# Group norm, depthwise and pointwise convolution, GELU, directional differences, residual sum

A Trainium2 kernel in raw Bass, and a series of changes to it. Each change is traced through the code, then its result is given.

The kernel walks the images two per body and each image in seven tiles of eight rows, with `xpad` holding two padded images. ScalarE measures and normalises the next image, starts the depthwise convolution in PSUM, applies GELU and applies scale and bias to the maps. TensorE makes the pointwise maps into three rotating PSUM groups, and VectorE runs the convolution taps, the group statistics and the products of maps with difference fields. GpSimd forms the scales, the difference fields, the low halves of split operands and most of the sums, and sends the sums, except those of the last image's last tile, with accumulating DMAs onto a copy of `x` in `out`. Apart from the matmuls of one accumulation group, hand-overs, also between two instructions of one engine, go through counting semaphores, and most thresholds in the bodies are computed from the step and unit numbers.

## The inputs

The reference program's inputs, by name, type and shape:

~~~text
x: float32 [16, 256, 56, 56]
L0_conv_dw_weight: float32 [256, 1, 3, 3]
L0_conv_pw_weight: float32 [2048, 256]
L0_conv_pw_bias: float32 [2048]
~~~

## The kernel

This version passes the check below.

~~~python
import concourse.bass as bass
from concourse import mybir
from contextlib import ExitStack
import itertools
def preact_directional_conv(nc, x, pw_t, pw_b, dw, out):
    F32, F32R = mybir.dt.float32, mybir.dt.float32r
    ALU, ACT, AX = mybir.AluOpType, mybir.ActivationFunctionType, mybir.AxisListType
    P = 128
    B, C, H, W = x.shape
    HALVES = C // P
    DIRS = 8
    ROWS = 8
    TILES = H // ROWS
    PX = ROWS * W
    HP, WP = H + 2, W + 2
    TR = ROWS + 2
    PLANE = HP * WP
    GROUP = 8
    EPS = 1e-5
    STEPS = 2 * TILES
    BODIES = B // 2
    BANK = 512
    SLICES = 2
    SROWS = H // SLICES
    UP, DOWN, NEG = 0, 4, slice(1, 4)
    PAIRS = ((1, 5), (2, 6), (3, 7), (0, 4))
    GX_ROW = (1, 0, 2)
    NP = len(PAIRS)
    UNITS = HALVES * NP
    TAPS = 9
    CENTER = TAPS // 2
    TAPS_DVE = tuple(t for t in range(TAPS) if t != CENTER)
    NT = len(TAPS_DVE)
    CSTEPS = TILES
    SINGLE = CSTEPS - 1
    XROWS = 2 * TR
    H_SLOT = (0, 1, 2, 3, 0, 1, 2, 3, 1, 0, 2, 1, 3, 2)
    H_SLOTS = 4
    FIELD_AT = (0, 1, 2, 0, 1, 2, 0, 2, 0, 1, 2, 0, 1, 2)
    FIELD_FRESH = (0, 3, 6, 7, 8, 11)
    GXR, GXW = 3 * ROWS + 2, W + 1
    GYR, GYW = 3 * ROWS + 1, W
    assert len(FIELD_AT) == STEPS == len(H_SLOT)
    MAP_GROUPS = 3
    CONV_BANK = 2 * MAP_GROUPS
    x_src = x.rearrange("b (g p) h w -> b g p h w", p=P)
    out_dst = out.rearrange("b (g p) h w -> b p g (h w)", p=P)
    x_all, out_all = x.rearrange("b c h w -> b c (h w)"), out.rearrange("b c h w -> b c (h w)")
    ctx = ExitStack()
    with ctx:
        def sb(name, shape, dt=F32):
            return ctx.enter_context(nc.sbuf_tensor(name, shape, dt))
        def sem(name):
            return ctx.enter_context(nc.semaphore(name))
        def window(base, dims):
            return bass.AP(base.tensor, base.offset, [list(base.ap[0])] + [list(d) for d in dims])
        xpad_t = [sb(f"xpad{i}", [P, HALVES * PLANE]) for i in range(2)]
        xpad = [t[:].rearrange("p (g r c) -> p g r c", g=HALVES, c=WP) for t in xpad_t]
        xn = [sb(f"xn{i}", [P, XROWS, WP]) for i in range(2)]
        hid = sb("hid", [P, 2, PX])
        hhi = sb("hhi", [P, H_SLOTS, 2, PX], F32R)
        hlo = sb("hlo", [P, H_SLOTS, 2, PX], F32R)
        PAIR_SUMS = HALVES * 2 * 2 * PX
        sums_t = sb("acc", [P, 2 * PAIR_SUMS + PAIR_SUMS // 2])
        acc = [sums_t[:, i * PAIR_SUMS:(i + 1) * PAIR_SUMS].rearrange("p (g s t x) -> p g s t x", g=HALVES, s=2, t=2)
               for i in range(2)]
        acc.append(sums_t[:, 2 * PAIR_SUMS:].rearrange("p (g s t x) -> p g s t x", g=HALVES, s=2, t=1))
        products = sb("products", [P, 5, 2, PX])
        GX_ALL = HALVES * GXR * GXW
        fields = sb("fields", [P, GX_ALL + HALVES * GYR * GYW])
        gx = fields[:, 0:GX_ALL].rearrange("p (g r c) -> p g r c", g=HALVES, c=GXW)
        gy = fields[:, GX_ALL:].rearrange("p (g r c) -> p g r c", g=HALVES, c=GYW)
        first = sums_t[:, 0:HALVES * H * W]
        first = first.rearrange("p (g c r w) -> p g c r w", g=HALVES, c=SLICES, w=W)
        w_raw = xpad_t[1][:, 0:HALVES * DIRS * C].rearrange("p (k m) -> p k m", k=HALVES)
        sb("gap", [P, 16])
        w_hi = sb("w_hi", [P, HALVES, DIRS * C], F32R)
        w_lo = sb("w_lo", [P, HALVES, DIRS * C], F32R)
        dw_f = sb("dw_f", [P, HALVES, 9])
        pb_f = sb("pb_f", [P, HALVES, DIRS])
        zeros = sb("zeros", [P, 2, WP])
        neg_half = sb("neg_half", [P, HALVES])
        squares_out = sb("squares_out", [P, SROWS, W], mybir.dt.bfloat16)
        part_sums = sb("part_sums", [P, HALVES, SLICES])
        part_neg = sb("part_neg", [P, HALVES, SLICES])
        part_sq = sb("part_sq", [P, HALVES, SLICES])
        part_var = sb("part_var", [P, HALVES, SLICES])
        moments = sb("moments", [P, 32])
        mom_t = sb("mom_t", [P, 32])
        sums = sb("sums", [P, 4])
        dev_s = sb("dev_s", [P, 32])
        mean_b = sb("mean_b", [P, 32])
        var_eps = sb("var_eps", [P, HALVES])
        rstd = [sb(f"rstd{i}", [P, HALVES]) for i in range(2)]
        shift = [sb(f"shift{i}", [P, HALVES]) for i in range(2)]
        bias = [sb(f"bias{i}", [P, HALVES, DIRS]) for i in range(2)]
        psum = ctx.enter_context(nc.psum_tensor("psum", [P, 8, BANK], F32))
        mean_t, dev_t, devs_t, devs_b = (psum[:, CONV_BANK + i // 2, PX + 32 * (i % 2):PX + 32 * (i % 2 + 1)]
                                         for i in range(4))
        def rows_of(par, g, c):
            return xpad[par][:, g, 1 + c * SROWS:1 + (c + 1) * SROWS, 1:W + 1]
        def conv_of(n, c):
            b = 2 if isinstance(n, int) and c == 1 else CONV_BANK
            return psum[:, b:b + 2, 0:PX]
        def maps(q):
            b = 2 * (q % MAP_GROUPS)
            return psum[:, b:b + 2, 0:PX]
        def unit_map(u, side):
            k, g = divmod(u, HALVES)
            return PAIRS[k][side], g
        def step_of(c):
            ip, s = (c // CSTEPS) % 2, c % CSTEPS
            return ip, s, s % 2, 2 * (s // 2)
        def place_of(n):
            b, t = divmod(n, TILES)
            if t == TILES - 1:
                return b, 2, b, t, 1
            k = b * TPAIRS + t // 2
            return b, k % 2, k // 2, t - t % 2, 2
        def sums_of(n):
            return acc[place_of(n)[1]][:, :, :, n % TILES - place_of(n)[3], :]
        def h_part(h, t, nl, kk):
            base = nl - t
            if t == TILES - 1:
                return h[:, H_SLOT[base + SINGLE], kk, :]
            return h[:, H_SLOT[base + 2 * (t // 2) + kk], t % 2, :]
        weights_in = sem("weights_in")
        small_in = sem("small_in")
        first_in = [[sem(f"first_in{g}{c}") for c in range(SLICES)] for g in range(HALVES)]
        x_in = [[sem(f"x_in{i}{g}") for g in range(HALVES)] for i in range(2)]
        laid = [sem(f"laid{i}") for i in range(2)]
        left_sent = [sem(f"left_sent{i}") for i in range(2)]
        all_sent = [sem(f"all_sent{i}") for i in range(3)]
        consts = sem("consts")
        pb_sum = sem("pb_sum")
        w_sum = sem("w_sum")
        w_hi_s = sem("w_hi_s")
        w_lo_s = sem("w_lo_s")
        first_s = sem("first_s")
        measure = sem("measure")
        stat = sem("stat")
        scales = sem("scales")
        wraps = sem("wraps")
        field_s = sem("field_s")
        xn_s = sem("xn_s")
        start_s = sem("start_s")
        tap_s = sem("tap_s")
        gelu_s = sem("gelu_s")
        hhi_s = sem("hhi_s")
        hlo_s = sem("hlo_s")
        maps_s = sem("maps_s")
        biased_s = sem("biased_s")
        scaled_s = sem("scaled_s")
        prod_s = sem("prod_s")
        added_s = sem("added_s")
        sends = sem("sends")
        fold_s = sem("fold_s")
        last_x = sem("last_x")
        final_s = sem("final_s")
        last_sent = [sem(f"last_sent{g}") for g in range(HALVES)]
        ADDS = NP - 1
        PROD0, ADD0 = UNITS, ADDS
        TPAIRS = TILES // 2
        HALF_STEPS = 2 * SLICES + 2
        MEASURES = HALVES * HALF_STEPS
        STAT = 11
        SCALES = 3
        CONSTS = 5
        PB_SUMS = 5
        FIRST = SLICES + 2 + 2 * (SLICES - 1)
        XN_OF = tuple(2 * HALVES - 1 if s == SINGLE else 2 if s < 2 else 1 for s in range(CSTEPS))
        START_OF = tuple(HALVES if s == SINGLE else 1 for s in range(CSTEPS))
        TAPS_OF = tuple(HALVES * NT if s == SINGLE else NT for s in range(CSTEPS))
        def upto(table, b0, c):
            return b0 * sum(table) + ((c // CSTEPS) * sum(table) + sum(table[:c % CSTEPS]))
        GELU_AT, START_AT, HHI_AT, NORM_AT = 1, 1, 2, 7
        WRAP_AT = (4, 3)
        MEASURE_AT = ((-1, 4), (-1, 6), (-1, 6), (0, 3), (0, 5), (0, 5), (1, 3), (1, 5), (1, 5), (2, 3), (2, 5), (2, 5))
        MEASURE_SECOND = ((0, 3), (0, 4), (0, 5), (0, 6), (1, 3), (1, 4), (1, 5), (1, 6), (2, 2), (2, 3), (2, 4), (2, 5))
        STATS_TILE, SCALES_TILE = 3, 3
        assert len(MEASURE_AT) == MEASURES
        block = ctx.enter_context(nc.Block())
        def run(body):
            for i in range(BODIES):
                body(i * STEPS, i * 2, i == BODIES - 1)
        @block.sync
        def _(sp):
            def load_image(b, par):
                for g in range(HALVES):
                    sp.dma_start(xpad[par][:, g, 1:H + 1, 1:W + 1], x_src[b, g]).then_inc(x_in[par][g], 16)
            for g in range(HALVES):
                for c in range(SLICES):
                    sp.dma_start(first[:, g, c], x_src[0, g, :, c * SROWS:(c + 1) * SROWS, :]).then_inc(
                        first_in[g][c], 16)
            sp.dma_start(dw_f[:], dw.rearrange("(g p) t -> p g t", p=P)).then_inc(small_in, 16)
            sp.dma_start(pb_f[:], pw_b).then_inc(small_in, 16)
            sp.dma_start(w_raw, pw_t.rearrange("(k p) m -> p k m", p=P)).then_inc(weights_in, 16)
            sp.wait_ge(w_lo_s, 1)
            load_image(1, 1)
            def body(n0, b0, last):
                for nl in range(STEPS):
                    t, par = nl % TILES, (nl // TILES) % 2
                    if t == 0:
                        sp.wait_ge(field_s, n0 * 2 + (2 * nl + 4))
                        sp.dma_start(out_all[b0 + par], x_all[b0 + par]).then_inc(laid[par], 16)
                    if t == TILES - 2 and not last:
                        sp.wait_ge(field_s, n0 * 2 + (2 * nl + 4))
                        load_image(b0 + par + 2, par)
            run(body)
            sp.wait_ge(laid[1], 16 * BODIES)
            for g in range(HALVES):
                sp.wait_ge(final_s, g + 1)
                sp.dma_start(out_dst[B - 1, :, g, (TILES - 1) * PX:TILES * PX],
                             products[:, g, 0, :]).then_inc(last_sent[g], 16)
            for g in range(HALVES):
                sp.wait_ge(last_sent[g], 16)
            for i in range(2):
                sp.wait_ge(all_sent[i], 16 * (B * TPAIRS // 2))
            sp.wait_ge(all_sent[2], 16 * (B - 1))
        @block.gpsimd
        def _(pool):
            nc.gpsimd.memset(neg_half[:], -0.5).then_inc(consts, 1)
            nc.gpsimd.memset(zeros[:], 0.0).then_inc(consts, 1)
            nc.gpsimd.memset(moments[:], 0.0).then_inc(consts, 1)
            for i in range(2):
                nc.gpsimd.memset(xn[i][:], 0.0).then_inc(consts, 1)
            pool.sem_inc(added_s, ADD0)
            pool.wait_ge(consts, CONSTS)
            for g in range(HALVES):
                for c in range(SLICES):
                    pool.wait_ge(first_in[g][c], 16)
                    nc.gpsimd.tensor_copy(rows_of(0, g, c), first[:, g, c]).then_inc(x_in[0][g], 16 // SLICES)
            def norm_scales(j, par):
                pool.wait_ge(stat, j * STAT + STAT)
                nc.gpsimd.tensor_tensor(rstd[par][:], var_eps[:], neg_half[:], ALU.pow).then_inc(scales, 1)
                pool.wait_ge(scales, j * SCALES + 1)
                nc.gpsimd.tensor_tensor(shift[par][:], mean_b[:, 0:3:2], rstd[par][:], ALU.mult).then_inc(scales, 1)
                nc.gpsimd.tensor_tensor(bias[par][:], pb_f[:], window(rstd[par][:], [[1, HALVES], [0, DIRS]]),
                                        ALU.mult).then_inc(scales, 1)
            def split_h(n, c):
                pool.wait_ge(hhi_s, n + (c + 1))
                slot = H_SLOT[c % STEPS]
                nc.gpsimd.tensor_tensor(hlo[:, slot], hid[:], hhi[:, slot].bitcast(F32),
                                        ALU.subtract).then_inc(hlo_s, 1)
            def differences(b0, nl, axis):
                t, ip = nl % TILES, (nl // TILES) % 2
                if t == 0 and axis == 0:
                    pool.wait_ge(wraps, b0 * 4 + (nl // TILES) * 4 + 4)
                lo = 0 if nl % STEPS in FIELD_FRESH else 1
                v, r, f = xpad[ip], t * ROWS, FIELD_AT[nl % STEPS] * ROWS
                if axis == 0:
                    nc.gpsimd.tensor_tensor(gx[:, :, f + 2 * lo:f + TR, :], v[:, :, r + 2 * lo:r + TR, 1:WP],
                                            v[:, :, r + 2 * lo:r + TR, 0:WP - 1],
                                            ALU.subtract).then_inc(field_s, 1)
                else:
                    nc.gpsimd.tensor_tensor(gy[:, :, f + lo:f + ROWS + 1, :], v[:, :, r + lo + 1:r + TR, 1:W + 1],
                                            v[:, :, r + lo:r + ROWS + 1, 1:W + 1],
                                            ALU.subtract).then_inc(field_s, 1)
            def add_pair(n0, nl, k):
                pool.wait_ge(prod_s, n0 * UNITS + (nl * UNITS + (k + 1) * HALVES + PROD0))
                if k > 1:
                    pool.wait_ge(added_s, n0 * ADDS + (nl * ADDS + k - 1 + ADD0))
                if k == 1:
                    a, p = sums_of(n0 + nl)[:, 1], products[:, 0]
                else:
                    a = sums_of(n0 + nl).rearrange("p g s x -> p (g s) x")
                    p = products[:, 2 * k - 3:2 * k - 1].rearrange("p g s x -> p (g s) x")
                nc.gpsimd.tensor_tensor(a, a, p, ALU.add).then_inc(added_s, 1)
            def send(n, sign, done):
                b, buf, used, t, width = place_of(n)
                pool.sem_inc(sends, 1)
                pool.dma_start(out_dst[b, :, :, t * PX:(t + width) * PX],
                               acc[buf][:, :, sign].rearrange("p g t x -> p g (t x)"),
                               accum_op=ALU.add).then_inc(done[buf], 16)
            def send_left(n):
                if n % TILES == 1:
                    pool.wait_ge(laid[n // TILES % 2], 16 * (n // TILES // 2 + 1))
                pool.wait_ge(added_s, (n + 1) * ADDS + ADD0)
                send(n, 0, left_sent)
            def send_right(n):
                b, buf, used, t, width = place_of(n)
                pool.wait_ge(left_sent[buf], 16 * (used + 1))
                send(n, 1, all_sent)
            def fold(n):
                pool.wait_ge(added_s, (n + 1) * ADDS + ADD0)
                a = sums_of(n)
                nc.gpsimd.tensor_tensor(a[:, :, 1], a[:, :, 1], a[:, :, 0], ALU.add).then_inc(fold_s, 1)
            def send_folded(n):
                pool.wait_ge(fold_s, n // TILES + 1)
                send(n, 1, all_sent)
            pool.wait_ge(pb_sum, PB_SUMS)
            norm_scales(0, 0)
            pool.wait_ge(w_hi_s, 1)
            nc.gpsimd.tensor_tensor(w_lo[:], w_raw, w_hi[:].bitcast(F32), ALU.subtract).then_inc(w_lo_s, 1)
            pool.wait_ge(first_s, FIRST)
            for axis in range(2):
                differences(0, 0, axis)
            split_h(0, 0)
            split_h(0, 1)
            def body(n0, b0, last):
                for nl in range(STEPS):
                    t, par = nl % TILES, nl // TILES
                    more = lambda k: not (last and nl + k >= STEPS)
                    n = n0 + nl
                    if more(1):
                        differences(b0, nl + 1, 0)
                    if t == 0 and n:
                        send_folded(n - 1)
                    elif t and t % 2 == 0:
                        send_left(n - 1)
                    if more(1):
                        differences(b0, nl + 1, 1)
                    if more(2):
                        split_h(n0, nl + 2)
                    if more(1):
                        add_pair(n0, nl, 1)
                    if t == SCALES_TILE and not (last and par):
                        norm_scales(b0 + par + 1, 1 - par)
                    if more(1):
                        add_pair(n0, nl, 2)
                    if t and t % 2 == 0:
                        send_right(n - 1)
                    if more(1):
                        add_pair(n0, nl, 3)
                        if t == TILES - 1:
                            fold(n)
            run(body)
        @block.scalar
        def _(act):
            def wrap(b, par):
                for g in range(HALVES):
                    act.wait_ge(x_in[par][g], (b - par) * 8 + 16)
                v = xpad[par]
                nc.scalar.copy(v[:, :, 1:H + 1, 0:1], v[:, :, 1:H + 1, W:W + 1]).then_inc(wraps, 1)
                nc.scalar.copy(v[:, :, 1:H + 1, W + 1:WP], v[:, :, 1:H + 1, 1:2]).then_inc(wraps, 1)
                act.wait_ge(wraps, b * 4 + 2)
                nc.scalar.copy(v[:, :, 0:1, :], v[:, :, H:H + 1, :]).then_inc(wraps, 1)
                nc.scalar.copy(v[:, :, H + 1:HP, :], v[:, :, 1:2, :]).then_inc(wraps, 1)
            def slice_sum(rows, g, c):
                nc.scalar.activation(squares_out[:], rows, ACT.Copy,
                                     accum_out=part_sums[:, g, c:c + 1]).then_inc(measure, 1)
            def minus_mean(g):
                nc.scalar.activation(part_neg[:, g, :], part_sums[:, g, :], ACT.Copy, scale=-1.0 / (H * W),
                                     accum_out=moments[:, 2 * g:2 * g + 1]).then_inc(measure, 1)
            def slice_squares(rows, g, c):
                nc.scalar.activation(squares_out[:], rows, ACT.Square, bias=moments[:, 2 * g:2 * g + 1],
                                     accum_out=part_sq[:, g, c:c + 1]).then_inc(measure, 1)
            def variance(g):
                nc.scalar.activation(part_var[:, g, :], part_sq[:, g, :], ACT.Copy, scale=1.0 / (H * W),
                                     accum_out=moments[:, 2 * g + 1:2 * g + 2]).then_inc(measure, 1)
            def measure_step(b, par, i):
                g, j = divmod(i, HALF_STEPS)
                if j == 0:
                    act.wait_ge(x_in[par][g], (b - par) * 8 + 16)
                if i:
                    act.wait_ge(measure, b * MEASURES + i)
                else:
                    act.wait_ge(stat, b * STAT)
                if j < SLICES:
                    slice_sum(rows_of(par, g, j), g, j)
                elif j == SLICES:
                    minus_mean(g)
                elif j <= 2 * SLICES:
                    slice_squares(rows_of(par, g, j - SLICES - 1), g, j - SLICES - 1)
                else:
                    variance(g)
            def measure_first():
                act.wait_ge(consts, CONSTS)
                for i in range(HALF_STEPS):
                    if i < SLICES:
                        act.wait_ge(first_in[0][i], 16)
                    if i:
                        act.wait_ge(measure, i)
                    if i < SLICES:
                        slice_sum(first[:, 0, i], 0, i)
                    elif i == SLICES:
                        minus_mean(0)
                    elif i <= 2 * SLICES:
                        slice_squares(first[:, 0, i - SLICES - 1], 0, i - SLICES - 1)
                    else:
                        variance(0)
                act.wait_ge(first_s, SLICES + 2)
                act.wait_ge(measure, HALF_STEPS)
                slice_squares(first[:, 1, SLICES - 1], 1, SLICES - 1)
                act.wait_ge(first_s, FIRST)
                act.wait_ge(measure, HALF_STEPS + 1)
                variance(1)
                act.sem_inc(measure, MEASURES - HALF_STEPS - 2)
            def normalise(b0, c):
                ip, s, g, t = step_of(c)
                to, v = xn[c % 2], xpad[ip]
                if s == 0:
                    act.wait_ge(scales, b0 * SCALES + ((c // CSTEPS) * SCALES + SCALES - 1))
                if s == SINGLE:
                    t = TILES - 1
                    halves = to[:].rearrange("p (g r) c -> p g r c", g=HALVES)
                    nc.scalar.copy(halves[:, :, TR - 1:TR, :], zeros[:, :, None, :]).then_inc(xn_s, 1)
                    for g in range(HALVES):
                        nc.scalar.activation(
                            halves[:, g, 0:TR - 1, 1:W + 1], v[:, g, t * ROWS:t * ROWS + TR - 1, 1:W + 1],
                            ACT.Identity, bias=shift[ip][:, g:g + 1], scale=rstd[ip][:, g:g + 1]).then_inc(xn_s, 1)
                    return
                r0 = 0 if t else 1
                if t == 0:
                    nc.scalar.copy(to[:, 0:1, :], zeros[:, 0:1, :]).then_inc(xn_s, 1)
                nc.scalar.activation(
                    to[:, r0:TR + ROWS, 1:W + 1], v[:, g, t * ROWS + r0:t * ROWS + TR + ROWS, 1:W + 1],
                    ACT.Identity, bias=shift[ip][:, g:g + 1], scale=rstd[ip][:, g:g + 1]).then_inc(xn_s, 1)
            def start_conv(n0, b0, c):
                ip, s, g, t = step_of(c)
                conv = conv_of(n0, c)
                act.wait_ge(xn_s, upto(XN_OF, b0, c + 1))
                if c >= 2:
                    act.wait_ge(gelu_s, n0 + (c if c > 2 else 1))
                if s == SINGLE:
                    for g in range(HALVES):
                        nc.scalar.activation(conv[:, g, :].rearrange("p (r c) -> p r c", c=W),
                                             xn[c % 2][:, g * TR + 1:g * TR + 1 + ROWS, 1:1 + W], ACT.Copy,
                                             scale=dw_f[:, g, CENTER:CENTER + 1]).then_inc(start_s, 1)
                    return
                nc.scalar.activation(conv.rearrange("p a (r c) -> p a r c", c=W),
                                     xn[c % 2][:, 1:1 + 2 * ROWS, 1:1 + W].rearrange("p (a r) c -> p a r c", a=2),
                                     ACT.Copy, scale=dw_f[:, g, CENTER:CENTER + 1]).then_inc(start_s, 1)
            def gelu(n0, b0, c):
                act.wait_ge(tap_s, upto(TAPS_OF, b0, c + 1))
                if c:
                    act.wait_ge(hlo_s, n0 + c)
                nc.scalar.activation(hid[:], conv_of(n0, c), ACT.Gelu).then_inc(gelu_s, 1)
            def split_h_hi(n0, c):
                act.wait_ge(gelu_s, n0 + (c + 1))
                nc.scalar.copy(hhi[:, H_SLOT[c % STEPS]], hid[:]).then_inc(hhi_s, 1)
            def add_bias(n0, nl, u):
                ip, q = (nl // TILES) % 2, nl * UNITS + u
                if u == 0 and nl % TILES == 0:
                    act.wait_ge(scales, (n0 + nl) // TILES * SCALES + SCALES)
                for side in range(2):
                    d, g = unit_map(u, side)
                    act.wait_ge(maps_s, n0 * (2 * UNITS) + (2 * q + side + 1))
                    m = maps(n0 * UNITS + q)[:, side, :]
                    nc.scalar.activation(m, m, ACT.Identity, bias=bias[ip][:, g, d:d + 1],
                                         scale=rstd[ip][:, g:g + 1]).then_inc(biased_s, 1)
            def measure_at(n, u):
                b, t = divmod(n, TILES)
                if t == TILES - 1:
                    b, t = b + 1, -1
                if b + 1 < B:
                    places = MEASURE_AT if b else MEASURE_SECOND
                    for i in range(MEASURES):
                        if places[i] == (t, u):
                            measure_step(b + 1, (b + 1) % 2, i)
            measure_first()
            wrap(0, 0)
            act.wait_ge(small_in, 32)
            for c in range(2):
                normalise(0, c)
                start_conv(0, 0, c)
            gelu(0, 0, 0)
            normalise(0, 2)
            start_conv(0, 0, 2)
            split_h_hi(0, 0)
            gelu(0, 0, 1)
            split_h_hi(0, 1)
            normalise(0, 3)
            def body(n0, b0, last):
                for nl in range(STEPS):
                    t, par = nl % TILES, nl // TILES
                    more = lambda k: not (last and nl + k >= STEPS)
                    for u in range(UNITS):
                        add_bias(n0, nl, u)
                        measure_at(n0 + nl, u)
                        if u == GELU_AT and more(2):
                            gelu(n0, b0, nl + 2)
                        if u == START_AT and more(3):
                            start_conv(n0, b0, nl + 3)
                        if u == HHI_AT and more(2):
                            split_h_hi(n0, nl + 2)
                        if u == NORM_AT and more(4):
                            normalise(b0, nl + 4)
                        if (t, u) == WRAP_AT and not (last and par):
                            wrap(b0 + par + 1, 1 - par)
            run(body)
        @block.vector
        def _(dve):
            def group_stats(b):
                done = [0]
                def then(ins):
                    ins.then_inc(stat, 1)
                    done[0] += 1
                def wait():
                    dve.wait_ge(stat, b * STAT + done[0])
                by8 = lambda v: v.rearrange("p (a e) -> p a e", e=GROUP)
                wide = lambda v: window(v, [[1, 32 // GROUP], [0, GROUP]])
                dve.wait_ge(measure, b * MEASURES + MEASURES)
                then(nc.vector.transpose(mom_t[:], moments[:]))
                yield
                wait()
                then(nc.vector.reduce_sum(sums[:], by8(mom_t[:]), axis=AX.X))
                yield
                wait()
                then(nc.vector.tensor_scalar(by8(mean_t), wide(sums[:]), 1.0 / GROUP, None, ALU.mult))
                yield
                wait()
                then(nc.vector.tensor_tensor(dev_t, mom_t[:], mean_t, ALU.subtract))
                then(nc.vector.tensor_tensor(dev_s[:], mom_t[:], mean_t, ALU.subtract))
                yield
                wait()
                then(nc.vector.tensor_tensor(dev_t, dev_t, dev_s[:], ALU.mult))
                yield
                wait()
                then(nc.vector.reduce_sum(sums[:], by8(dev_t), axis=AX.X))
                yield
                wait()
                then(nc.vector.tensor_scalar(by8(devs_t), wide(sums[:]), 1.0 / GROUP, None, ALU.mult))
                yield
                wait()
                then(nc.vector.transpose(mean_b[:], mean_t))
                then(nc.vector.transpose(devs_b, devs_t))
                yield
                wait()
                then(nc.vector.scalar_tensor_tensor(var_eps[:], mean_b[:, 1:4:2], EPS, devs_b[:, 0:3:2],
                                                    ALU.add, ALU.add))
                yield
            def product(n0, nl, u, to):
                t, q = nl % TILES, nl * UNITS + u
                k, g = divmod(u, HALVES)
                r = FIELD_AT[nl] * ROWS
                if u == 0:
                    dve.wait_ge(field_s, n0 * 2 + (2 * nl + 2))
                if k < len(GX_ROW):
                    at = (g * GXR + r + GX_ROW[k]) * GXW
                    field = window(fields[:, at:at + 1], [[1, 2], [GXW, ROWS], [1, W]])
                else:
                    at = GX_ALL + (g * GYR + r) * GYW
                    field = window(fields[:, at:at + 1], [[GYW, 2], [GYW, ROWS], [1, W]])
                dve.wait_ge(biased_s, n0 * (2 * UNITS) + (2 * q + 2))
                return nc.vector.tensor_tensor(to.rearrange("p s (r c) -> p s r c", c=W),
                                               maps(n0 * UNITS + q).rearrange("p s (r c) -> p s r c", c=W), field, ALU.mult)
            def first_product(n0, nl, g):
                b, buf, used, t, width = place_of(n0 + nl)
                if g == 0 and nl % TILES == t and used:
                    dve.wait_ge(all_sent[buf], 16 * used)
                product(n0, nl, g, sums_of(n0 + nl)[:, g]).then_inc(prod_s, 1)
            def second_product(n0, nl):
                product(n0, nl, HALVES, maps((n0 + nl) * UNITS + HALVES)).then_inc(scaled_s, 1)
            def second_add(n0, nl):
                u = HALVES
                dve.wait_ge(prod_s, n0 * UNITS + (nl * UNITS + 1 + PROD0))
                dve.wait_ge(scaled_s, n0 + (nl + 1))
                a = sums_of(n0 + nl)[:, 0]
                nc.vector.tensor_tensor(a, maps((n0 + nl) * UNITS + u), a, ALU.add).then_inc(prod_s, 1)
            def kept_product(n0, nl, u):
                k, g = divmod(u, HALVES)
                if g == 0 or k == 1:
                    dve.wait_ge(added_s, n0 * ADDS + (nl * ADDS + k - ADDS + ADD0))
                product(n0, nl, u, products[:, 2 * k - 3 + g if k > 1 else 0]).then_inc(prod_s, 1)
            def last_tile(n0, nl):
                n, par = n0 + nl, (nl // TILES) % 2
                a, r = sums_of(n), 1 + (TILES - 1) * ROWS
                first_product(n0, nl, 0)
                first_product(n0, nl, 1)
                dve.wait_ge(added_s, n * ADDS + ADD0)
                for u in range(HALVES, UNITS):
                    g = u % HALVES
                    if u == UNITS - HALVES:
                        dve.wait_ge(prod_s, n * UNITS + u + PROD0)
                        right = a[:, :, 1].rearrange("p g (r c) -> p g r c", c=W)
                        nc.vector.tensor_tensor(right, right, xpad[par][:, :, r:r + ROWS, 1:W + 1],
                                                ALU.add).then_inc(last_x, 1)
                    product(n0, nl, u, maps(n * UNITS + u)).then_inc(scaled_s, 1)
                    dve.wait_ge(prod_s, n * UNITS + (u - HALVES) + 1 + PROD0)
                    dve.wait_ge(scaled_s, n + (u - HALVES) + 1)
                    if u == UNITS - HALVES:
                        dve.wait_ge(last_x, 1)
                    nc.vector.tensor_tensor(a[:, g], maps(n * UNITS + u), a[:, g], ALU.add).then_inc(prod_s, 1)
                    if u >= UNITS - HALVES:
                        dve.wait_ge(prod_s, n * UNITS + u + 1 + PROD0)
                        nc.vector.tensor_tensor(products[:, g, 0, :], a[:, g, 0], a[:, g, 1],
                                                ALU.add).then_inc(final_s, 1)
            def tap(n0, b0, c, j):
                ip, s, g, t = step_of(c)
                conv = conv_of(n0, c)
                ky, kx = divmod(TAPS_DVE[j], 3)
                if s == SINGLE:
                    for g in range(HALVES):
                        if j == 0:
                            dve.wait_ge(start_s, upto(START_OF, b0, c) + (g + 1))
                        else:
                            dve.wait_ge(tap_s, upto(TAPS_OF, b0, c) + (2 * (j - 1) + g + 1))
                        d = conv[:, g, :].rearrange("p (r c) -> p r c", c=W)
                        nc.vector.scalar_tensor_tensor(
                            d, xn[c % 2][:, g * TR + ky:g * TR + ky + ROWS, kx:kx + W],
                            dw_f[:, g, TAPS_DVE[j]:TAPS_DVE[j] + 1], d, ALU.mult, ALU.add).then_inc(tap_s, 1)
                    return
                if j == 0:
                    dve.wait_ge(start_s, upto(START_OF, b0, c + 1))
                else:
                    dve.wait_ge(tap_s, upto(TAPS_OF, b0, c) + j)
                d = conv.rearrange("p a (r c) -> p a r c", c=W)
                nc.vector.scalar_tensor_tensor(
                    d, xn[c % 2][:, ky:ky + 2 * ROWS, kx:kx + W].rearrange("p (a r) c -> p a r c", a=2),
                    dw_f[:, g, TAPS_DVE[j]:TAPS_DVE[j] + 1], d, ALU.mult, ALU.add).then_inc(tap_s, 1)
            def measure_first():
                dve.wait_ge(consts, CONSTS)
                centered = fields[:, 0:SROWS * W]
                for c in range(SLICES):
                    dve.wait_ge(first_in[1][c], 16)
                    nc.vector.reduce_sum(part_sums[:, 1, c:c + 1], first[:, 1, c].rearrange("p r w -> p (r w)"),
                                         axis=AX.X).then_inc(first_s, 1)
                dve.wait_ge(first_s, SLICES)
                nc.vector.reduce_sum(sums[:, 0:1], part_sums[:, 1, :], axis=AX.X).then_inc(first_s, 1)
                dve.wait_ge(first_s, SLICES + 1)
                nc.vector.tensor_scalar(moments[:, 2:3], sums[:, 0:1], -1.0 / (H * W), None,
                                        ALU.mult).then_inc(first_s, 1)
                for c in range(SLICES - 1):
                    dve.wait_ge(first_s, SLICES + 2 + 2 * c)
                    nc.vector.tensor_scalar(centered, first[:, 1, c].rearrange("p r w -> p (r w)"),
                                            moments[:, 2:3], None, ALU.add).then_inc(first_s, 1)
                    dve.wait_ge(first_s, SLICES + 3 + 2 * c)
                    nc.vector.scalar_tensor_tensor(centered, centered, 1.0, centered, ALU.mult, ALU.mult,
                                                   accum_out=part_sq[:, 1, c:c + 1]).then_inc(first_s, 1)
            def join(v, n, done):
                part = lambda d: v[:, :, d * n:(d + 1) * n]
                nc.vector.scalar_tensor_tensor(part(UP), part(UP), -1.0, part(2), ALU.mult,
                                               ALU.subtract).then_inc(done, 1)
                nc.vector.tensor_tensor(part(DOWN), part(DOWN), part(3), ALU.add).then_inc(done, 1)
                dve.wait_ge(done, 1)
                nc.vector.tensor_tensor(part(UP), part(UP), part(6), ALU.subtract).then_inc(done, 1)
                dve.wait_ge(done, 2)
                nc.vector.tensor_tensor(part(DOWN), part(DOWN), part(7), ALU.add).then_inc(done, 1)
                rest = v[:, :, NEG.start * n:NEG.stop * n]
                nc.vector.tensor_scalar(rest, rest, -1.0, None, ALU.mult).then_inc(done, 1)
            measure_first()
            dve.wait_ge(small_in, 32)
            join(pb_f, 1, pb_sum)
            dve.wait_ge(first_s, FIRST)
            for _step in group_stats(0):
                pass
            dve.wait_ge(weights_in, 16)
            join(w_raw, C, w_sum)
            dve.wait_ge(w_sum, PB_SUMS)
            nc.vector.tensor_copy(w_hi[:], w_raw).then_inc(w_hi_s, 1)
            dve.sem_inc(prod_s, PROD0)
            for c in range(3):
                for j in range(NT):
                    tap(0, 0, c, j)
            stats = iter(())
            def stats_next():
                for _step in itertools.islice(stats, 1):
                    pass
            def body(n0, b0, last):
                nonlocal stats
                for nl in range(STEPS):
                    t, par = nl % TILES, nl // TILES
                    taps = iter(range(NT) if not (last and nl + 3 >= STEPS) else ())
                    def tap_next():
                        for j in itertools.islice(taps, 1):
                            tap(n0, b0, nl + 3, j)
                    if last and nl == STEPS - 1:
                        last_tile(n0, nl)
                        return
                    first_product(n0, nl, 0)
                    first_product(n0, nl, 1)
                    if t == STATS_TILE and not (last and par):
                        stats = iter(group_stats(b0 + par + 1))
                    stats_next()
                    stats_next()
                    tap_next()
                    stats_next()
                    second_product(n0, nl)
                    second_add(n0, nl)
                    stats_next()
                    tap_next()
                    stats_next()
                    kept_product(n0, nl, 3)
                    stats_next()
                    tap_next()
                    stats_next()
                    kept_product(n0, nl, 4)
                    stats_next()
                    tap_next()
                    stats_next()
                    kept_product(n0, nl, 5)
                    tap_next()
                    kept_product(n0, nl, 6)
                    tap_next()
                    tap_next()
                    kept_product(n0, nl, 7)
                    tap_next()
            run(body)
        @block.tensor
        def _(pe):
            def make_maps(n0, nl, u):
                t, q = nl % TILES, nl * UNITS + u
                need = nl + (1 if t == TILES - 1 else 2)
                wanted = t % 2 == 0
                pe.wait_ge(prod_s, n0 * UNITS + (q - MAP_GROUPS + 1 + PROD0))
                if u == 0 and wanted:
                    pe.wait_ge(hhi_s, n0 + need)
                for side in range(2):
                    d, g = unit_map(u, side)
                    col = d * C + g * P
                    steps = [(w, hhi, kk) for kk in range(HALVES) for w in (w_hi, w_lo)]
                    steps += [(w_hi, hlo, kk) for kk in range(HALVES)]
                    for s, (w, h, kk) in enumerate(steps):
                        if u == 0 and side == 0 and s == 2 * HALVES and wanted:
                            pe.wait_ge(hlo_s, n0 + need)
                        last = nc.tensor.matmul(maps(n0 * UNITS + q)[:, side, :], w[:, kk, col:col + P], h_part(h, t, nl, kk),
                                                start=s == 0, stop=s == len(steps) - 1)
                    last.then_inc(maps_s, 1)
            pe.wait_ge(w_lo_s, 1)
            def body(n0, b0, last):
                for nl in range(STEPS):
                    for u in range(UNITS):
                        make_maps(n0, nl, u)
            run(body)
def kernel(x, L0_conv_dw_weight, L0_conv_pw_weight, L0_conv_pw_bias):
    import numpy as np
    import concourse.bacc as bacc
    from concourse.bass_utils import run_bass_kernel_spmd
    x = np.ascontiguousarray(x)
    order = [0, 2, 4, 5, 1, 3, 6, 7]
    c = x.shape[1]
    pw = np.asarray(L0_conv_pw_weight).reshape(8, c, c)[order].reshape(8 * c, c)
    pb = np.asarray(L0_conv_pw_bias).reshape(8, -1, 128)[order]
    arrays = {
        "x": x,
        "pw_t": np.ascontiguousarray(pw.T),
        "pw_b": np.ascontiguousarray(pb.transpose(2, 1, 0)),
        "dw": np.ascontiguousarray(L0_conv_dw_weight).reshape(x.shape[1], 9),
    }
    nc = bacc.Bacc("TRN2", target_bir_lowering=False, num_devices=1)
    args = {k: nc.dram_tensor(k, a.shape, mybir.dt.from_np(a.dtype), kind="ExternalInput").ap()
            for k, a in arrays.items()}
    out = nc.dram_tensor("out", x.shape, mybir.dt.float32, kind="ExternalOutput").ap()
    preact_directional_conv(nc, out=out, **args)
    r = run_bass_kernel_spmd(nc, [arrays], core_ids=[0])
    return r.results[0]["out"]
~~~

## The check

Each version is built for the chip and then run in the instruction-level simulator with its race detector on. The run must end, and the outputs must be finite and agree with the reference within bounds. A version can fail by a data race (a PSUM bank conflict among them), a semaphore race, a deadlock, NaN or inf, wrong values, a read of memory that it has not written, or a refusal by the build. The simulator fills memory that was never written with NaN and refuses most reads of bytes that still belong to an earlier tile.

## Change 1, to the kernel above

~~~diff
--- before.py
+++ after.py
@@ -436,7 +436,7 @@
                 for side in range(2):
                     d, g = unit_map(u, side)
                     act.wait_ge(maps_s, n0 * (2 * UNITS) + (2 * q + side + 1))
-                    m = maps(n0 * UNITS + q)[:, side, :]
+                    m = maps(q)[:, side, :]
                     nc.scalar.activation(m, m, ACT.Identity, bias=bias[ip][:, g, d:d + 1],
                                          scale=rstd[ip][:, g:g + 1]).then_inc(biased_s, 1)
             def measure_at(n, u):
@@ -534,14 +534,14 @@
                     field = window(fields[:, at:at + 1], [[GYW, 2], [GYW, ROWS], [1, W]])
                 dve.wait_ge(biased_s, n0 * (2 * UNITS) + (2 * q + 2))
                 return nc.vector.tensor_tensor(to.rearrange("p s (r c) -> p s r c", c=W),
-                                               maps(n0 * UNITS + q).rearrange("p s (r c) -> p s r c", c=W), field, ALU.mult)
+                                               maps(q).rearrange("p s (r c) -> p s r c", c=W), field, ALU.mult)
             def first_product(n0, nl, g):
                 b, buf, used, t, width = place_of(n0 + nl)
                 if g == 0 and nl % TILES == t and used:
                     dve.wait_ge(all_sent[buf], 16 * used)
                 product(n0, nl, g, sums_of(n0 + nl)[:, g]).then_inc(prod_s, 1)
             def second_product(n0, nl):
-                product(n0, nl, HALVES, maps((n0 + nl) * UNITS + HALVES)).then_inc(scaled_s, 1)
+                product(n0, nl, HALVES, maps(nl * UNITS + HALVES)).then_inc(scaled_s, 1)
             def second_add(n0, nl):
                 u = HALVES
                 dve.wait_ge(prod_s, n0 * UNITS + (nl * UNITS + 1 + PROD0))
~~~

This change makes `add_bias`, `product` and `second_product` pick their PSUM map group from the index within the body, leaving out the `n0` term. Two things are to be checked: whether `maps(q)` names the group that `make_maps` fills at `n0 * UNITS + q` in every body, and whether `second_product` writes the group that `second_add` reads.

`assert len(FIELD_AT) == STEPS == len(H_SLOT)` fixes `STEPS` at 14, and `UNITS` is 8, so the second body has `n0 * UNITS` = 112. `maps` takes its index modulo 3, and 112 % 3 is 1. There `make_maps` fills group 1, banks 2 and 3, for the first unit, while `add_bias` at `q = 0` takes `maps(0)`, group 0, banks 0 and 1. Group 0 holds unit 111, the last of the first body, which `add_bias` rescaled in place.

That activation waits for `maps_s` at 225. The matmuls behind this count waited for `prod_s` at 112 - 3 + 1 + 8 = 118, which covers products through unit 109. The `hhi_s` and `hlo_s` waits of that unit need nothing of unit 111 either. In between, ScalarE waits only for `maps_s` at 224, for the other side of unit 111, behind which stands `prod_s` at 117, and for `scales`, raised back at `SCALES_TILE`. So ScalarE reads bank 0 unordered with its own write for unit 111: a data race.

`second_product` is a second fault: `maps(2)` is group 2, while `second_add` reads `maps(114)`, group 0. It is met later, because it waits for `biased_s` of unit 2.

Verdict: it fails with a data race.

Result: the version failed with a data race.

~~~text
RaceCondition: Single-core race (core 0)
READ(psum) without proper synchronization with prior op WRITE(psum) which is Activation instruction #348, but this READ is only synchronized with Activation instructions through #346.
Prior Instruction I-2689 : ACT Activation wait:S[maps_s]>=223 out=[dt.float32@psum_set:[[4096, 128], [1, 448]]] in=[dt.float32@psum_set:[[4096, 128], [1, 448]], dt.float32@bias1_set+8:[[16, 128], [1, 1]], dt.float32@rstd1_set+1:[[2, 128], [1, 1]], 0] func=ActivationFunctionType.Identity  update:S[biased_s]++1
Current Instruction I-2695 : ACT Activation wait:S[maps_s]>=225 out=[dt.float32@psum_set:[[4096, 128], [1, 448]]] in=[dt.float32@psum_set:[[4096, 128], [1, 448]], dt.float32@bias0_set+1:[[16, 128], [1, 1]], dt.float32@rstd0_set:[[2, 128], [1, 1]], 0] func=ActivationFunctionType.Identity  update:S[biased_s]++1
~~~

## Change 2, to the kernel above

~~~diff
--- before.py
+++ after.py
@@ -288,13 +288,11 @@
             def send_folded(n):
                 pool.wait_ge(fold_s, n // TILES + 1)
                 send(n, 1, all_sent)
-            pool.wait_ge(pb_sum, PB_SUMS)
             norm_scales(0, 0)
+            for axis in range(2):
+                differences(0, 0, axis)
             pool.wait_ge(w_hi_s, 1)
             nc.gpsimd.tensor_tensor(w_lo[:], w_raw, w_hi[:].bitcast(F32), ALU.subtract).then_inc(w_lo_s, 1)
-            pool.wait_ge(first_s, FIRST)
-            for axis in range(2):
-                differences(0, 0, axis)
             split_h(0, 0)
             split_h(0, 1)
             def body(n0, b0, last):
@@ -683,8 +681,8 @@
                     tap_next()
                     kept_product(n0, nl, 6)
                     tap_next()
+                    kept_product(n0, nl, 7)
                     tap_next()
-                    kept_product(n0, nl, 7)
                     tap_next()
             run(body)
         @block.tensor
~~~

This change removes two start-up waits from the GpSimd stream, moves the first `differences` calls ahead of the `w_lo` subtraction, and issues `kept_product(n0, nl, 7)` one tap earlier. Two things are to be checked: whether `pb_f` is complete when `norm_scales(0, 0)` reads it, and whether the measuring pass is done with `fields` before `differences` writes there.

`norm_scales(0, 0)` opens with `pool.wait_ge(stat, j * STAT + STAT)`, a wait for 11. Only `group_stats(0)` raises `stat` that far, with eleven instructions that VectorE issues after `join(pb_f, 1, pb_sum)`. VectorE's queue is strict FIFO, and the Trainium skill's page "VectorE: DVE Perf Modes" reports one intervening Vector instruction as enough for a later Vector instruction to see an earlier write. The eleven stand behind `join` in that queue, and GpSimd waits for the increments they make on completion, so `pb_f` is complete when `bias` is formed.

`centered` is the first `SROWS * W` columns of `fields`, inside `gx`. Its last user raises `first_s` to 6, which is `FIRST`, and `dve.wait_ge(first_s, FIRST)` precedes `group_stats(0)`. GpSimd issues `differences` behind its wait for `stat`, so the columns are free. The `wraps` wait needs only `wrap(0, 0)`, which needs nothing of `w_lo`.

`kept_product(n0, nl, 7)` has `g` = 1 and adds no `added_s` wait; unit 6 made it. Its `biased_s` wait needs no tap of `nl + 3`, and eight `tap_next` calls remain.

Verdict: it passes the check.

Result: the version passed the check.

## Change 3, to the kernel above

~~~diff
--- before.py
+++ after.py
@@ -80,11 +80,13 @@
         pb_f = sb("pb_f", [P, HALVES, DIRS])
         zeros = sb("zeros", [P, 2, WP])
         neg_half = sb("neg_half", [P, HALVES])
+        spare = sb("spare", [P, HALVES])
         squares_out = sb("squares_out", [P, SROWS, W], mybir.dt.bfloat16)
         part_sums = sb("part_sums", [P, HALVES, SLICES])
         part_neg = sb("part_neg", [P, HALVES, SLICES])
         part_sq = sb("part_sq", [P, HALVES, SLICES])
         part_var = sb("part_var", [P, HALVES, SLICES])
+        chunk_stats = sb("chunk_stats", [P, H // 7, 6])
         moments = sb("moments", [P, 32])
         mom_t = sb("mom_t", [P, 32])
         sums = sb("sums", [P, 4])
@@ -134,6 +136,7 @@
         consts = sem("consts")
         pb_sum = sem("pb_sum")
         w_sum = sem("w_sum")
+        negated = sem("negated")
         w_hi_s = sem("w_hi_s")
         w_lo_s = sem("w_lo_s")
         first_s = sem("first_s")
@@ -166,8 +169,9 @@
         STAT = 11
         SCALES = 3
         CONSTS = 5
-        PB_SUMS = 5
-        FIRST = SLICES + 2 + 2 * (SLICES - 1)
+        PB_SUMS = 4
+        ROWS_STAT = 7
+        FIRST = SLICES * (SROWS // ROWS_STAT) + 2
         XN_OF = tuple(2 * HALVES - 1 if s == SINGLE else 2 if s < 2 else 1 for s in range(CSTEPS))
         START_OF = tuple(HALVES if s == SINGLE else 1 for s in range(CSTEPS))
         TAPS_OF = tuple(HALVES * NT if s == SINGLE else NT for s in range(CSTEPS))
@@ -289,6 +293,7 @@
                 pool.wait_ge(fold_s, n // TILES + 1)
                 send(n, 1, all_sent)
             pool.wait_ge(pb_sum, PB_SUMS)
+            pool.wait_ge(negated, 1)
             norm_scales(0, 0)
             pool.wait_ge(w_hi_s, 1)
             nc.gpsimd.tensor_tensor(w_lo[:], w_raw, w_hi[:].bitcast(F32), ALU.subtract).then_inc(w_lo_s, 1)
@@ -379,13 +384,7 @@
                         slice_squares(first[:, 0, i - SLICES - 1], 0, i - SLICES - 1)
                     else:
                         variance(0)
-                act.wait_ge(first_s, SLICES + 2)
-                act.wait_ge(measure, HALF_STEPS)
-                slice_squares(first[:, 1, SLICES - 1], 1, SLICES - 1)
-                act.wait_ge(first_s, FIRST)
-                act.wait_ge(measure, HALF_STEPS + 1)
-                variance(1)
-                act.sem_inc(measure, MEASURES - HALF_STEPS - 2)
+                act.sem_inc(measure, MEASURES - HALF_STEPS)
             def normalise(b0, c):
                 ip, s, g, t = step_of(c)
                 to, v = xn[c % 2], xpad[ip]
@@ -448,9 +447,16 @@
                     for i in range(MEASURES):
                         if places[i] == (t, u):
                             measure_step(b + 1, (b + 1) % 2, i)
+            act.wait_ge(consts, CONSTS)
+            nc.scalar.activation(spare[:], neg_half[:], ACT.Copy)
             measure_first()
+            act.wait_ge(small_in, 32)
+            rest = pb_f[:, :, NEG]
+            nc.scalar.activation(rest, rest, ACT.Copy, scale=-1.0).then_inc(negated, 1)
             wrap(0, 0)
-            act.wait_ge(small_in, 32)
+            act.wait_ge(weights_in, 16)
+            rest = w_raw[:, :, NEG.start * C:NEG.stop * C]
+            nc.scalar.activation(rest, rest, ACT.Copy, scale=-1.0).then_inc(negated, 1)
             for c in range(2):
                 normalise(0, c)
                 start_conv(0, 0, c)
@@ -601,23 +607,16 @@
                     dw_f[:, g, TAPS_DVE[j]:TAPS_DVE[j] + 1], d, ALU.mult, ALU.add).then_inc(tap_s, 1)
             def measure_first():
                 dve.wait_ge(consts, CONSTS)
-                centered = fields[:, 0:SROWS * W]
+                per = SROWS // ROWS_STAT
                 for c in range(SLICES):
                     dve.wait_ge(first_in[1][c], 16)
-                    nc.vector.reduce_sum(part_sums[:, 1, c:c + 1], first[:, 1, c].rearrange("p r w -> p (r w)"),
-                                         axis=AX.X).then_inc(first_s, 1)
-                dve.wait_ge(first_s, SLICES)
-                nc.vector.reduce_sum(sums[:, 0:1], part_sums[:, 1, :], axis=AX.X).then_inc(first_s, 1)
-                dve.wait_ge(first_s, SLICES + 1)
-                nc.vector.tensor_scalar(moments[:, 2:3], sums[:, 0:1], -1.0 / (H * W), None,
-                                        ALU.mult).then_inc(first_s, 1)
-                for c in range(SLICES - 1):
-                    dve.wait_ge(first_s, SLICES + 2 + 2 * c)
-                    nc.vector.tensor_scalar(centered, first[:, 1, c].rearrange("p r w -> p (r w)"),
-                                            moments[:, 2:3], None, ALU.add).then_inc(first_s, 1)
-                    dve.wait_ge(first_s, SLICES + 3 + 2 * c)
-                    nc.vector.scalar_tensor_tensor(centered, centered, 1.0, centered, ALU.mult, ALU.mult,
-                                                   accum_out=part_sq[:, 1, c:c + 1]).then_inc(first_s, 1)
+                    for r in range(per):
+                        rows = first[:, 1, c, r * ROWS_STAT:(r + 1) * ROWS_STAT, :].rearrange("p r w -> p (r w)")
+                        nc.vector.bn_stats(chunk_stats[:, c * per + r, :], rows).then_inc(first_s, 1)
+                dve.wait_ge(first_s, FIRST - 2)
+                nc.vector.bn_aggr(moments[:, 2:4], chunk_stats[:].rearrange("p n s -> p (n s)")).then_inc(first_s, 1)
+                dve.wait_ge(first_s, FIRST - 1)
+                nc.vector.tensor_scalar(moments[:, 2:3], moments[:, 2:3], -1.0, None, ALU.mult).then_inc(first_s, 1)
             def join(v, n, done):
                 part = lambda d: v[:, :, d * n:(d + 1) * n]
                 nc.vector.scalar_tensor_tensor(part(UP), part(UP), -1.0, part(2), ALU.mult,
@@ -627,8 +626,6 @@
                 nc.vector.tensor_tensor(part(UP), part(UP), part(6), ALU.subtract).then_inc(done, 1)
                 dve.wait_ge(done, 2)
                 nc.vector.tensor_tensor(part(DOWN), part(DOWN), part(7), ALU.add).then_inc(done, 1)
-                rest = v[:, :, NEG.start * n:NEG.stop * n]
-                nc.vector.tensor_scalar(rest, rest, -1.0, None, ALU.mult).then_inc(done, 1)
             measure_first()
             dve.wait_ge(small_in, 32)
             join(pb_f, 1, pb_sum)
@@ -638,6 +635,7 @@
             dve.wait_ge(weights_in, 16)
             join(w_raw, C, w_sum)
             dve.wait_ge(w_sum, PB_SUMS)
+            dve.wait_ge(negated, 2)
             nc.vector.tensor_copy(w_hi[:], w_raw).then_inc(w_hi_s, 1)
             dve.sem_inc(prod_s, PROD0)
             for c in range(3):
~~~

This change measures the first image's second half with `bn_stats` and `bn_aggr`, moves the negation of `pb_f` and `w_raw` to ScalarE, and adds an early activation into `spare`. Two things are to be checked: whether `group_stats(0)` starts only once `moments` is complete, and whether `join` and the ScalarE negations are ordered on the slices of `pb_f` and `w_raw` they share.

ScalarE's `measure_first` raises `measure` six times, and `act.sem_inc(measure, MEASURES - HALF_STEPS)` adds 6, so the wait for 12 in `group_stats(0)` needs every increment. VectorE raises `first_s` eight times with `bn_stats`, once with `bn_aggr` and once with the sign change of `moments[:, 2:3]`. That is 10, which is `FIRST`, and `dve.wait_ge(first_s, FIRST)` stands before `group_stats(0)`. `moments` is complete there.

The first instruction of `join(pb_f, 1, pb_sum)` reads `part(2)`. ScalarE negates `pb_f[:, :, NEG]`, directions 1 to 3, in place. Each engine is held by `small_in` at 32 and by its own measuring pass, and up to that point neither waits on a semaphore that the other raises. VectorE waits for `negated` only at 2, after both joins.

So the read of direction 2 is unordered with ScalarE's write: a data race. With the negation first, `part(UP)` takes direction 2 with the wrong sign. `w_raw` has the same fault behind `weights_in`, and both engines come to it after `pb_f`.

Verdict: it fails with a data race.

Result: the version failed with a data race.

~~~text
RaceCondition: Single-core race (core 0)
READ(pb_f) without proper synchronization with prior op WRITE(pb_f) which is Activation instruction #8, but this READ is only synchronized with Activation instructions through #0.
Prior Instruction I-1999 : ACT Activation wait:S[small_in]>=32 out=[dt.float32@pb_f_set+1:[[16, 128], [8, 2], [1, 3]]] in=[dt.float32@pb_f_set+1:[[16, 128], [8, 2], [1, 3]], 0, -1, 0] func=ActivationFunctionType.Copy  update:S[negated]++1
[cut]
~~~

## Change 4, to the kernel above

~~~diff
--- before.py
+++ after.py
@@ -85,6 +85,7 @@
         part_neg = sb("part_neg", [P, HALVES, SLICES])
         part_sq = sb("part_sq", [P, HALVES, SLICES])
         part_var = sb("part_var", [P, HALVES, SLICES])
+        chunk_stats = sb("chunk_stats", [P, H // 7, 6])
         moments = sb("moments", [P, 32])
         mom_t = sb("mom_t", [P, 32])
         sums = sb("sums", [P, 4])
@@ -134,6 +135,7 @@
         consts = sem("consts")
         pb_sum = sem("pb_sum")
         w_sum = sem("w_sum")
+        negated = sem("negated")
         w_hi_s = sem("w_hi_s")
         w_lo_s = sem("w_lo_s")
         first_s = sem("first_s")
@@ -166,8 +168,9 @@
         STAT = 11
         SCALES = 3
         CONSTS = 5
-        PB_SUMS = 5
-        FIRST = SLICES + 2 + 2 * (SLICES - 1)
+        PB_SUMS = 4
+        ROWS_STAT = 7
+        FIRST = SLICES * (SROWS // ROWS_STAT) + 2
         XN_OF = tuple(2 * HALVES - 1 if s == SINGLE else 2 if s < 2 else 1 for s in range(CSTEPS))
         START_OF = tuple(HALVES if s == SINGLE else 1 for s in range(CSTEPS))
         TAPS_OF = tuple(HALVES * NT if s == SINGLE else NT for s in range(CSTEPS))
@@ -289,6 +292,7 @@
                 pool.wait_ge(fold_s, n // TILES + 1)
                 send(n, 1, all_sent)
             pool.wait_ge(pb_sum, PB_SUMS)
+            pool.wait_ge(negated, 1)
             norm_scales(0, 0)
             pool.wait_ge(w_hi_s, 1)
             nc.gpsimd.tensor_tensor(w_lo[:], w_raw, w_hi[:].bitcast(F32), ALU.subtract).then_inc(w_lo_s, 1)
@@ -379,13 +383,7 @@
                         slice_squares(first[:, 0, i - SLICES - 1], 0, i - SLICES - 1)
                     else:
                         variance(0)
-                act.wait_ge(first_s, SLICES + 2)
-                act.wait_ge(measure, HALF_STEPS)
-                slice_squares(first[:, 1, SLICES - 1], 1, SLICES - 1)
-                act.wait_ge(first_s, FIRST)
-                act.wait_ge(measure, HALF_STEPS + 1)
-                variance(1)
-                act.sem_inc(measure, MEASURES - HALF_STEPS - 2)
+                act.sem_inc(measure, MEASURES - HALF_STEPS)
             def normalise(b0, c):
                 ip, s, g, t = step_of(c)
                 to, v = xn[c % 2], xpad[ip]
@@ -448,9 +446,16 @@
                     for i in range(MEASURES):
                         if places[i] == (t, u):
                             measure_step(b + 1, (b + 1) % 2, i)
+            act.wait_ge(consts, CONSTS)
+            nc.scalar.activation(squares_out[:, 0, 0:2], neg_half[:], ACT.Copy)
             measure_first()
+            act.wait_ge(small_in, 32)
+            rest = pb_f[:, :, NEG]
+            nc.scalar.activation(rest, rest, ACT.Copy, scale=-1.0).then_inc(negated, 1)
             wrap(0, 0)
-            act.wait_ge(small_in, 32)
+            act.wait_ge(weights_in, 16)
+            rest = w_raw[:, :, NEG.start * C:NEG.stop * C]
+            nc.scalar.activation(rest, rest, ACT.Copy, scale=-1.0).then_inc(negated, 1)
             for c in range(2):
                 normalise(0, c)
                 start_conv(0, 0, c)
@@ -601,23 +606,16 @@
                     dw_f[:, g, TAPS_DVE[j]:TAPS_DVE[j] + 1], d, ALU.mult, ALU.add).then_inc(tap_s, 1)
             def measure_first():
                 dve.wait_ge(consts, CONSTS)
-                centered = fields[:, 0:SROWS * W]
+                per = SROWS // ROWS_STAT
                 for c in range(SLICES):
                     dve.wait_ge(first_in[1][c], 16)
-                    nc.vector.reduce_sum(part_sums[:, 1, c:c + 1], first[:, 1, c].rearrange("p r w -> p (r w)"),
-                                         axis=AX.X).then_inc(first_s, 1)
-                dve.wait_ge(first_s, SLICES)
-                nc.vector.reduce_sum(sums[:, 0:1], part_sums[:, 1, :], axis=AX.X).then_inc(first_s, 1)
-                dve.wait_ge(first_s, SLICES + 1)
-                nc.vector.tensor_scalar(moments[:, 2:3], sums[:, 0:1], -1.0 / (H * W), None,
-                                        ALU.mult).then_inc(first_s, 1)
-                for c in range(SLICES - 1):
-                    dve.wait_ge(first_s, SLICES + 2 + 2 * c)
-                    nc.vector.tensor_scalar(centered, first[:, 1, c].rearrange("p r w -> p (r w)"),
-                                            moments[:, 2:3], None, ALU.add).then_inc(first_s, 1)
-                    dve.wait_ge(first_s, SLICES + 3 + 2 * c)
-                    nc.vector.scalar_tensor_tensor(centered, centered, 1.0, centered, ALU.mult, ALU.mult,
-                                                   accum_out=part_sq[:, 1, c:c + 1]).then_inc(first_s, 1)
+                    for r in range(per):
+                        rows = first[:, 1, c, r * ROWS_STAT:(r + 1) * ROWS_STAT, :].rearrange("p r w -> p (r w)")
+                        nc.vector.bn_stats(chunk_stats[:, c * per + r, :], rows).then_inc(first_s, 1)
+                dve.wait_ge(first_s, FIRST - 2)
+                nc.vector.bn_aggr(moments[:, 2:4], chunk_stats[:].rearrange("p n s -> p (n s)")).then_inc(first_s, 1)
+                dve.wait_ge(first_s, FIRST - 1)
+                nc.vector.tensor_scalar(moments[:, 2:3], moments[:, 2:3], -1.0, None, ALU.mult).then_inc(first_s, 1)
             def join(v, n, done):
                 part = lambda d: v[:, :, d * n:(d + 1) * n]
                 nc.vector.scalar_tensor_tensor(part(UP), part(UP), -1.0, part(2), ALU.mult,
@@ -627,8 +625,6 @@
                 nc.vector.tensor_tensor(part(UP), part(UP), part(6), ALU.subtract).then_inc(done, 1)
                 dve.wait_ge(done, 2)
                 nc.vector.tensor_tensor(part(DOWN), part(DOWN), part(7), ALU.add).then_inc(done, 1)
-                rest = v[:, :, NEG.start * n:NEG.stop * n]
-                nc.vector.tensor_scalar(rest, rest, -1.0, None, ALU.mult).then_inc(done, 1)
             measure_first()
             dve.wait_ge(small_in, 32)
             join(pb_f, 1, pb_sum)
@@ -638,6 +634,7 @@
             dve.wait_ge(weights_in, 16)
             join(w_raw, C, w_sum)
             dve.wait_ge(w_sum, PB_SUMS)
+            dve.wait_ge(negated, 2)
             nc.vector.tensor_copy(w_hi[:], w_raw).then_inc(w_hi_s, 1)
             dve.sem_inc(prod_s, PROD0)
             for c in range(3):
~~~

This change measures the first image's second half with `bn_stats` and `bn_aggr`, negates `pb_f` and `w_raw` on ScalarE, and adds an early activation into `squares_out`. Two things are to be checked: whether `join` and the negations are ordered on the slices they share, and whether the early write to `squares_out` is ordered before the writes in `measure_first`.

`join(pb_f, 1, pb_sum)` on VectorE reads `part(2)` and `part(3)`, and ScalarE negates directions 1 to 3 of `pb_f` in place. Both wait for `small_in` at 32, and VectorE waits for `negated` only after both joins. The two are unordered, on `w_raw` as well, and a negation that runs first spoils the sums. ScalarE reaches its negations only after `measure_first`, so this fault is not the first to be met.

The early activation writes `squares_out[:, 0, 0:2]` and carries no `then_inc`. The next activation is `slice_sum(first[:, 0, i], 0, i)` at `i = 0`, which writes all 28 rows of `squares_out`, those two elements included. Before it stand waits on `consts`, raised by GpSimd, and on `first_in[0][0]`, raised by a DMA; `if i:` skips the wait on `measure`. None of them tells that the early write has finished.

Two overlapping writes thus have no order: a data race at the first measuring step. No printed line reads `squares_out`, so this one breaks only the detector's rule and would not harm a chip.

Verdict: it fails with a data race.

Result: the version failed with a data race.

~~~text
RaceCondition: Single-core race (core 0)
WRITE(squares_out) without proper synchronization with prior op WRITE(squares_out) which is Activation instruction #1, but this WRITE is only synchronized with Activation instructions through #0.
Prior Instruction I-1982 : ACT Activation wait:S[consts]>=5 out=[dt.bfloat16@squares_out_set:[[1568, 128], [1, 2]]] in=[dt.float32@neg_half_set:[[2, 128], [1, 2]], 0, 1, 0] func=ActivationFunctionType.Copy 
Current Instruction I-1985 : ACT Activation wait:S[first_in00]>=16 out=[dt.bfloat16@squares_out_set:[[1568, 128], [1, 1568]], dt.float32@part_sums_set:[[4, 128], [1, 1]]] in=[dt.float32@acc_set:[[8960, 128], [1, 1568]], 0, 1, 0] func=ActivationFunctionType.Copy  update:S[measure]++1
~~~
